# A change to a kernel

A Trainium2 kernel in raw Bass. Each change is traced through the code before it is run; then its result is given, and at the end why.

## The inputs

From the reference program:

~~~python
kernel_name = 'mk_flamingo_gated_d1_seqx_r2_133ca2'
~~~

The reference program's inputs, by name, type and shape:

~~~text
x: float32 [16, 512, 512]
ctx_1024: float32 [16, 512, 512]
mask_SxS2_bk0: bool [512, 512]
g_xattn: float32 [1]
g_ffn: float32 [1]
L0_xattn_Wq: float32 [512, 16, 32]
L0_xattn_Wk: float32 [512, 4, 32]
L0_xattn_Wv: float32 [512, 4, 32]
L0_xattn_Wo: float32 [128, 512]
L0_ffn_gate_w: float32 [512, 8]
L0_ffn_gate_b: float32 [8]
L0_ffn_w1: float32 [8, 512, 2048]
L0_ffn_b1: float32 [8, 2048]
L0_ffn_w2: float32 [8, 2048, 512]
L0_ffn_b2: float32 [8, 512]
~~~

## The kernel

This version passes the check below. Parts that the changes do not touch are left out, as marked.

~~~python
from contextlib import ExitStack
import numpy as np
import concourse.bass as bass
from concourse import mybir
ALU = mybir.AluOpType
ACT = mybir.ActivationFunctionType
AX = mybir.AxisListType
F32 = mybir.dt.float32
F32R = mybir.dt.float32r
I32 = mybir.dt.int32
U32 = mybir.dt.uint32
U8 = mybir.dt.uint8
P = 128
BATCHES, S, D = 16, 512, 512
TOKENS = BATCHES * S
NT = S // P
ND = D // P
QH, KVH, HD = 16, 4, 32
G = QH // KVH
PARTS = P // HD
UNITS = NT * KVH
E, TOP_K, FF = 8, 2, 2048
NF = FF // P
CAP = int(1.25 * TOKENS / E)
CT = CAP // P
ROWS = TOKENS + CAP
EPS = 1e-5
SCALE = float(HD) ** -0.5
MASKED = -3.0e38
FAR = 65536.0
def since(eng, sem, count, passed=None):
    if isinstance(count, int):
        if count > 0:
            eng.wait_ge(sem, count)
    else:
        eng.wait_ge(sem, count)
        if passed is not None:
            eng.sem_inc(passed, 1)
def product(nc, out, w_hi, w_lo, x_hi, x_lo, start, stop):
    nc.tensor.matmul(out, w_lo, x_hi, start=start, stop=False)
    nc.tensor.matmul(out, w_hi, x_lo, start=False, stop=False)
    return nc.tensor.matmul(out, w_hi, x_hi, start=False, stop=stop)
def attention_phase(nc, a):
    with ExitStack() as ctx:
        def sb(name, shape, dt=F32):
            return ctx.enter_context(nc.sbuf_tensor(name, shape, dt))
        def ps(name, shape):
            return ctx.enter_context(nc.psum_tensor(name, shape, F32))
        def sem(name):
            return ctx.enter_context(nc.semaphore(name))
        ident = sb("ident", [P, P])
        upto = sb("upto", [P, P])
        ones = sb("ones", [P, P])
# ... lines 54 to 66 left out
        gate_w = sb("gate_w", [P, ND, E])
        gate_b = sb("gate_b", [P, E])
# ... lines 69 to 80 left out
        stats = sb("stats", [P, NT, 6])
        mean_var = sb("mean_var", [P, NT, 2])
# ... lines 83 to 91 left out
        x_again = sb("x_again", [P, 2, D])
        x2 = sb("x2", [P, 2, D])
        stats2 = sb("stats2", [P, 6])
# ... lines 95 to 98 left out
        xn2T = sb("xn2T", [P, ND, P])
        logits = sb("logits", [P, NT, E])
# ... lines 101 to 103 left out
        chosen = sb("chosen", [P, TOP_K, NT, E])
        either = sb("either", [P, NT, E])
        before = sb("before", [P, E])
        counted = sb("counted", [P, E])
        gap = sb("gap", [P, NT])
        ratio = sb("ratio", [P, NT])
        denom = sb("denom", [P, NT])
# ... lines 111 to 120 left out
        a_ps = ps("a_ps", [P, 2, S])
        y_ps = ps("y_ps", [P, S])
        o_bank = ps("o_bank", [P, S])
        o_ps, oT_ps, rank_ps = o_bank[:, 0:P], y_ps[:, 0:P], y_ps[:, 0:NT * E]
        passed = sem("passed")
        weights_in = sem("weights_in")
        consts_set = sem("consts_set")
# ... lines 128 to 135 left out
        again_in = [sem(f"again_in{i}") for i in range(2)]
        x2_out = [sem(f"x2_out{i}") for i in range(2)]
        xn2_out = [sem(f"xn2_out{i}") for i in range(2)]
        routed = sem("routed")
        stats_set = sem("stats_set")
        aggr_set = sem("aggr_set")
        ln_step = sem("ln_step")
        xn_set = sem("xn_set")
        a_made = sem("a_made")
        a_hi = sem("a_hi")
        a_lo = sem("a_lo")
# ... lines 147 to 158 left out
        y_made = sem("y_made")
        x2_set = sem("x2_set")
        stats2_set = sem("stats2_set")
        aggr2_set = sem("aggr2_set")
        ln2_step = sem("ln2_step")
        xn2_set = sem("xn2_set")
        xn2T_made = sem("xn2T_made")
        xn2T_set = sem("xn2T_set")
        logits_made = sem("logits_made")
        logits_set = sem("logits_set")
        gate_step = sem("gate_step")
        gate_pool = sem("gate_pool")
        ratio_set = sem("ratio_set")
        ranked = sem("ranked")
        before_step = sem("before_step")
        info_step = sem("info_step")
        A_STEPS = [("c", 0), ("c", 1), ("c", 2), ("c", 3), ("k", 0), ("v", 0),
                   ("x", 0), ("x", 1), ("x", 2), ("x", 3), ("q", 0)]
        NA = len(A_STEPS)
        LO_AT = {j: n for n, j in enumerate(j for j, (what, _) in enumerate(A_STEPS) if what != "v")}
        NLO = len(LO_AT)
        J_K, J_V, J_Q = 4, 5, 10
        LOADS = 9
        NCONST = 13
        NTABLES = 2 * (ROWS - TOKENS) // P + 1
        GD, GP = 11, 5
        RING = [("A", 0), ("A", 1), ("X", 1), ("A", 2), ("A", 3), ("A", 4), ("A", 5), ("X", 2), ("A", 6),
                ("A", 7), ("A", 8), ("A", 9), ("X", 3), ("A", 10), ("X", 0)]
        def ring_bank(user, par):
            return a_ps[:, (RING.index(user) + par) % 2]
        def ring_par(q, pp):
            return pp if q == 0 else 1 - pp
        def ring_free(eng, user, b):
            r = RING.index(user) - 2
            while isinstance(b, int) and RING[r % len(RING)][0] == "A" and b + r // len(RING) + 1 >= BATCHES:
                r -= 2
            of = b + r // len(RING)
            if isinstance(of, int) and of < -1:
                return
            what, k = RING[r % len(RING)]
            if what == "A":
                n = of + 1
                since(eng, a_hi, n * NA + k + 1)
                since(eng, a_lo, n * NLO + sum(j <= k for j in LO_AT))
            else:
                since(eng, logits_set, (of if k == 0 else of - 1) * NT + k + 1)
        x_v = a["x"].rearrange("b (t p) d -> b p t d", p=P)
        c_v = a["ctx"].rearrange("b (t p) d -> b p t d", p=P)
        x_t = a["x"].rearrange("b (t p) d -> (b t) p d", p=P)
        out_t = a["out"].rearrange("(n p) d -> n p d", p=P)
        tab_t = a["xn2_table"].rearrange("(n p) d -> n p d", p=P)
        def bodies(emit, eng):
            emit(-1, 1, False, False, True)
            emit(0, 0, True, False, True)
            with eng.Fori(0, (BATCHES - 4) // 2) as i:
                emit(i * 2 + 1, 1, True, True, True)
                emit(i * 2 + 2, 0, True, True, True)
            emit(BATCHES - 3, 1, True, True, True)
            emit(BATCHES - 2, 0, True, True, True)
            emit(BATCHES - 1, 1, True, True, False)
            emit(BATCHES, 0, False, True, False)
        def due(slot, b, par, main, prev, n, first, every=1):
            for at, bb, pp, live in ((slot, b, par, main), (slot + UNITS, b - 1, 1 - par, prev)):
                k, rest = divmod(at - first, every)
                if live and rest == 0 and 0 <= k < n:
                    return k, bb, pp
            return None
# ... lines 226 to 273 left out
            def stack(n, par, to, of, parts, j, done):
                since(sp, a_hi, n * NA + j + 1, passed)
                since(sp, a_lo, n * NLO + LO_AT[j] + 1, passed)
                for g, part in enumerate(parts):
                    for h in range(KVH):
                        sp.dma_start(to[par][g * HD:(g + 1) * HD, h, :].bitcast(F32),
                                     of[part][h * HD:(h + 1) * HD, :].bitcast(F32)).then_inc(done, 16)
# ... lines 281 to 285 left out
        def _(pool):
# ... lines 287 to 308 left out
            def layernorm_scale(r, sh, mean, var, half, chain, done):
                nc.gpsimd.tensor_scalar(r, var, EPS, None, ALU.add).then_inc(chain, 1)
                nc.gpsimd.tensor_scalar(sh, mean, -1.0, None, ALU.mult).then_inc(chain, 1)
                since(pool, chain, done + 2, passed)
                nc.gpsimd.tensor_tensor(r, r, half, ALU.pow).then_inc(chain, 1)
                since(pool, chain, done + 3, passed)
                nc.gpsimd.tensor_tensor(sh, sh, r, ALU.mult).then_inc(chain, 1)
                since(pool, chain, done + 4, passed)
            def emit(b, par, main, prev, nxt):
                n = b + 1
                for s in range(UNITS):
                    if s == 4 and nxt:
# ... lines 321 to 327 left out
                        for t in range(NT):
                            nc.gpsimd.tensor_scalar(xn[:, t], x_sb[:, t], rstd[:, t:t + 1], shift[:, t:t + 1],
                                                    ALU.mult, ALU.add).then_inc(xn_set, 1)
                    if it := due(s, b, par, main, prev, NT, 10, 4):
                        q, bb, _ = it
                        m = bb * NT + q
                        since(pool, aggr2_set, m + 1, passed)
# ... lines 335 to 339 left out
                        nc.gpsimd.tensor_scalar(xn2[:, q % 2], x2[:, q % 2], rstd2[:], shift2[:],
                                                ALU.mult, ALU.add).then_inc(xn2_set, 1)
                    if it := due(s, b, par, main, prev, 1, 28):
                        _, bb, _ = it
                        since(pool, gate_step, (bb + 1) * GD + 4, passed)
                        nc.gpsimd.tensor_tensor(either[:], chosen[:, 0], chosen[:, 1], ALU.add).then_inc(gate_pool, 1)
                        nc.gpsimd.tensor_copy(counted[:], before[:]).then_inc(gate_pool, 1)
                        nc.gpsimd.tensor_tensor(gap[:], best[:, :, 1], best[:, :, 0], ALU.subtract)\
                            .then_inc(gate_pool, 1)
                        since(pool, gate_pool, bb * GP + 3, passed)
                        for t in range(NT):
                            nc.gpsimd.tensor_tensor(before[:], before[:], either[:, t], ALU.add)\
                                .then_inc(before_step, 1)
                            since(pool, before_step, bb * NT + t + 1, passed)
                    if it := due(s, b, par, main, prev, 1, 30):
# ... lines 355 to 358 left out
                        nc.gpsimd.tensor_scalar(info[:, 0, :, 1].bitcast(F32), share[:], g_tanh[:, 1:2], None,
                                                ALU.mult).then_inc(info_step, 1)
                        nc.gpsimd.tensor_tensor(ratio[:], ratio[:], share[:], ALU.mult).then_inc(gate_pool, 1)
                        since(pool, gate_pool, bb * GP + 4, passed)
                        nc.gpsimd.tensor_scalar(info[:, 1, :, 1].bitcast(F32), ratio[:], g_tanh[:, 1:2], None,
                                                ALU.mult).then_inc(info_step, 1)
                        since(pool, info_step, bb * 4 + 4, passed)
                        nc.gpsimd.tensor_scalar(token_f[:], token_f[:], float(S), None, ALU.add).then_inc(gate_pool, 1)
                    if it := due(s, b, par, main, prev, 1, 31):
                        _, bb, _ = it
                        since(pool, gate_step, (bb + 1) * GD + GD, passed)
                        for k in range(TOP_K):
                            for t in range(NT):
                                nc.gpsimd.indirect_dma_start(
                                    out=a["slot_table"], out_offset=bass.IndirectOffsetOnAxis(
                                        ap=slot_i[:, k, t:t + 1], axis=0),
                                    in_=info[:, k, t, :], in_offset=None,
                                    bounds_check=E * CAP - 1, oob_is_err=False).then_inc(routed, 16)
                        since(pool, routed, (bb + 1) * (TOP_K * NT * 16), passed)
            bodies(emit, pool)
        @block.scalar
        def _(act):
            act.wait_ge(weights_in, 16 * LOADS)
            nc.scalar.activation(g_tanh[:], g_raw[:], ACT.Tanh).then_inc(tanh_set, 1)
            def emit(b, par, main, prev, nxt):
                n = b + 1
                for s in range(UNITS):
# ... lines 386 to 389 left out
                                             scale=-1.0, accum_out=row_sum[:, u:u + 1]).then_inc(exped, 1)
                    if nxt and s < NA:
                        what, k = A_STEPS[s]
                        bank = ring_bank(("A", s), par)
                        act.wait_ge(a_made, n * NA + s + 1)
                        if what in "cx":
                            since(act, a_made, (n - 1) * NA + (J_V if what == "c" else J_Q) + 1)
# ... lines 397 to 399 left out
                        else:
                            since(act, k_stacked if what == "k" else q_stacked, n * (PARTS * KVH * 16))
                            to = (k_flat if what == "k" else q_flat)[0][:]
                        nc.scalar.activation(to, bank, ACT.Copy).then_inc(a_hi, 1)
                    if it := due(s, b, par, main, prev, NT, 8, 4):
                        q, bb, _ = it
                        act.wait_ge(oT_made, bb * NT + q + 1)
                        since(act, y_made, bb * NT + q)
                        nc.scalar.activation(oT_hi[:], oT_ps, ACT.Copy).then_inc(oT_hi_set, 1)
                    if it := due(s, b, par, main, prev, NT, 13, 4):
                        q, bb, pp = it
                        act.wait_ge(xn2T_made, bb * NT + q + 1)
                        since(act, logits_made, bb * NT + q)
                        nc.scalar.activation(xn2T[:].rearrange("p c t -> p (c t)"), ring_bank(("X", q), ring_par(q, pp)),
                                             ACT.Copy).then_inc(xn2T_set, 1)
                    if (it := due(s, b, par, main, prev, UNITS, 2)) and it[0] % 2 == 1:
                        u, bb, _ = it
                        act.wait_ge(turned, bb * UNITS + u + 1)
                        since(act, weighed, bb * UNITS + u - 1)
                        nc.scalar.activation(pT_sb[:, 1], pT_ps[:, 1], ACT.Copy).then_inc(pT_odd, 1)
                    if it := due(s, b, par, main, prev, 1, 29):
                        _, bb, _ = it
                        act.wait_ge(gate_pool, bb * GP + 3)
                        nc.scalar.activation(ratio[:], gap[:], ACT.Exp).then_inc(ratio_set, 1)
            bodies(emit, act)
        @block.vector
        def _(dve):
            prep = [0]
            def then(ins):
                prep[0] += 1
                ins.then_inc(prep_step, 1)
                dve.wait_ge(prep_step, prep[0])
# ... lines 432 to 451 left out
            def emit(b, par, main, prev, nxt):
                n = b + 1
                for s in range(UNITS):
# ... lines 455 to 462 left out
                            o_sb[:].rearrange("p (h e) -> p h e", h=KVH),
                            o_ps.rearrange("p (h e) -> p h e", h=KVH),
                            inv_sum[:].unsqueeze(2).to_broadcast([P, KVH, HD]), ALU.mult).then_inc(o_set, 1)
                    if main:
                        q, h = divmod(s, KVH)
                        since(dve, scored, b * UNITS + s + 1, passed)
                        since(dve, turned, b * UNITS + s - 3, passed)
                        nc.vector.tensor_tensor_reduce(probs[:, s % 4], score_ps[:, s % 2], mask_bias[:, q], -SCALE,
                                                       1e30, ALU.add, ALU.min, row_min[:, s % 4]).then_inc(masked, 1)
                    if nxt and s in LO_AT:
                        what, k = A_STEPS[s]
# ... lines 474 to 476 left out
                        else:
                            hi, lo = hi[:], lo[:]
                        dve.wait_ge(a_hi, n * NA + s + 1)
                        nc.vector.tensor_tensor(lo, ring_bank(("A", s), par), hi.bitcast(F32), ALU.subtract)\
                            .then_inc(a_lo, 1)
                    if it := due(s, b, par, main, prev, NT, 8, 4):
                        q, bb, _ = it
                        dve.wait_ge(oT_hi_set, bb * NT + q + 1)
                        nc.vector.tensor_tensor(oT_lo[:], oT_ps, oT_hi[:].bitcast(F32), ALU.subtract)\
                            .then_inc(oT_lo_set, 1)
                    if (it := due(s, b, par, main, prev, UNITS, 2)) and it[0] % 2 == 0:
                        u, bb, _ = it
                        dve.wait_ge(turned, bb * UNITS + u + 1)
                        since(dve, weighed, bb * UNITS + u - 1)
                        nc.vector.tensor_copy(pT_sb[:, 0], pT_ps[:, 0]).then_inc(pT_even, 1)
                    if it := due(s, b, par, main, prev, NT, 10, 4):
                        q, bb, _ = it
                        m = bb * NT + q
                        dve.wait_ge(y_made, m + 1)
                        dve.wait_ge(again_in[q % 2], (bb * 2 + q // 2 + 1) * 16)
                        since(dve, x2_out[q % 2], (bb * 2 + q // 2) * 16)
                        since(dve, xn2_set, m - 1)
                        nc.vector.tensor_tensor(x2[:, q % 2], y_ps[:], x_again[:, q % 2], ALU.add).then_inc(x2_set, 1)
                        dve.wait_ge(x2_set, m + 1)
                        nc.vector.bn_stats(stats2[:], x2[:, q % 2]).then_inc(stats2_set, 1)
                        since(dve, stats2_set, m + 1, passed)
                        since(dve, ln2_step, m * 4, passed)
                        nc.vector.bn_aggr(mean_var2[:], stats2[:]).then_inc(aggr2_set, 1)
                    if nxt and s < NT:
                        dve.wait_ge(x_in, (n + 1) * 16)
                        nc.vector.bn_stats(stats[:, s], x_sb[:, s]).then_inc(stats_set, 1)
                        since(dve, stats_set, n * NT + s + 1, passed)
                        since(dve, ln_step, n * 4, passed)
                        nc.vector.bn_aggr(mean_var[:, s], stats[:, s]).then_inc(aggr_set, 1)
                    if it := due(s, b, par, main, prev, NT, 14, 4):
                        q, bb, pp = it
                        dve.wait_ge(logits_made, bb * NT + q + 1)
                        nc.vector.tensor_tensor(logits[:, q], ring_bank(("X", q), ring_par(q, pp))[:, 0:E], gate_b[:],
                                                ALU.add).then_inc(logits_set, 1)
                    if it := due(s, b, par, main, prev, 1, 27):
                        _, bb, _ = it
                        g = (bb + 1) * GD
                        since(dve, logits_set, (bb + 1) * NT, passed)
                        for t in range(NT):
                            last = nc.vector.max(best[:, t], logits[:, t])
                        last.then_inc(gate_step, 1)
                        since(dve, gate_step, g + 1, passed)
                        for t in range(NT):
                            last = nc.vector.max_index(best_no[:, t], best[:, t], logits[:, t])
                        last.then_inc(gate_step, 1)
                        dve.wait_ge(gate_step, g + 2)
                        nc.vector.tensor_copy(best_f[:], best_no[:, :, 0:TOP_K]).then_inc(gate_step, 1)
                        dve.wait_ge(gate_step, g + 3)
                        for k in range(TOP_K):
                            last = nc.vector.tensor_tensor(
                                chosen[:, k], expert_no[:].unsqueeze(1).to_broadcast([P, NT, E]),
                                best_f[:, :, k:k + 1].to_broadcast([P, NT, E]), ALU.is_equal)
                        last.then_inc(gate_step, 1)
                    if it := due(s, b, par, main, prev, 1, 30):
                        _, bb, _ = it
                        g = (bb + 1) * GD
                        dve.wait_ge(ratio_set, bb + 1)
                        nc.vector.tensor_scalar(denom[:], ratio[:], 1.0, None, ALU.add).then_inc(gate_step, 1)
                        dve.wait_ge(gate_step, g + 5)
                        nc.vector.reciprocal(share[:], denom[:]).then_inc(gate_step, 1)
                    if it := due(s, b, par, main, prev, 1, 31):
                        _, bb, _ = it
                        g = (bb + 1) * GD
                        dve.wait_ge(ranked, bb + 1)
                        ranks = rank_ps.rearrange("p (t e) -> p t e", e=E)
                        nc.vector.tensor_tensor(slot_e[:], ranks, slot_base[:].unsqueeze(1).to_broadcast([P, NT, E]),
                                                ALU.add)
                        nc.vector.tensor_scalar(over_e[:], ranks, float(CAP), FAR, ALU.is_gt, ALU.mult)\
                            .then_inc(gate_step, 1)
                        dve.wait_ge(gate_step, g + 7)
                        nc.vector.tensor_tensor(slot_e[:], slot_e[:], over_e[:], ALU.add).then_inc(gate_step, 1)
                        dve.wait_ge(gate_step, g + 8)
                        for k in range(TOP_K):
                            last = nc.vector.tensor_tensor(picked[:, k], chosen[:, k], slot_e[:], ALU.mult)
                        last.then_inc(gate_step, 1)
                        dve.wait_ge(gate_step, g + 9)
                        nc.vector.tensor_reduce(slot_f[:], picked[:], AX.X, ALU.add).then_inc(gate_step, 1)
                        dve.wait_ge(gate_step, g + 10)
                        nc.vector.tensor_copy(slot_i[:], slot_f[:]).then_inc(gate_step, 1)
            bodies(emit, dve)
        @block.tensor
        def _(pe):
            pe.wait_ge(prepared, 1)
            pe.wait_ge(consts_set, NCONST)
            def turn(to, of):
                return nc.tensor.transpose(to, of, ident[:])
            def prepare(n, par, j):
                what, k = A_STEPS[j]
                bank = ring_bank(("A", j), 1 - par)
                ring_free(pe, ("A", j), n - 1)
                if what in "cx":
                    if what == "c":
                        pe.wait_ge(ctx_in, (n + 1) * 16)
                    else:
                        pe.wait_ge(xn_set, (n + 1) * NT)
                    of = ctx_sb if what == "c" else xn
                    for t in range(NT):
                        last = turn(bank[:, t * P:(t + 1) * P], of[:, t, k * P:(k + 1) * P])
                else:
                    through = 4 if what in "kv" else 10
                    pe.wait_ge(a_hi, n * NA + through)
                    pe.wait_ge(a_lo, n * NLO + sum(i < through for i in LO_AT))
                    w_hi, w_lo = w_split[what]
                    x_hi, x_lo = xT if what == "q" else cT
                    if what == "v":
                        for t in range(NT):
                            for c in range(ND):
                                last = product(nc, bank[:, t * P:(t + 1) * P], x_hi[:, c, t * P:(t + 1) * P],
                                               x_lo[:, c, t * P:(t + 1) * P], w_hi[:, c], w_lo[:, c],
                                               c == 0, c == ND - 1)
                    else:
                        for c in range(ND):
                            last = product(nc, bank, w_hi[:, c], w_lo[:, c], x_hi[:, c], x_lo[:, c],
                                           c == 0, c == ND - 1)
                last.then_inc(a_made, 1)
            def emit(b, par, main, prev, nxt):
                n = b + 1
                for s in range(UNITS):
                    if main:
# ... lines 601 to 605 left out
                        nc.tensor.matmul(score_ps[:, s % 2], q_stack[par][:, h, q * P:(q + 1) * P], k_stack[par][:, h],
                                         start=True, stop=True).then_inc(scored, 1)
                    if nxt and s < NA:
                        prepare(n, 1 - par, s)
# ... lines 610 to 616 left out
                    if it := due(s, b, par, main, prev, NT, 8, 4):
                        q, bb, _ = it
                        m = bb * NT + q
                        pe.wait_ge(o_set, m + 1)
                        since(pe, x2_set, m)
                        if q == 2:
                            since(pe, gate_step, bb * GD + 7)
                        turn(oT_ps, o_sb[:]).then_inc(oT_made, 1)
                    if it := due(s, b, par, main, prev, NT, 9, 4):
                        q, bb, _ = it
                        m = bb * NT + q
                        pe.wait_ge(oT_hi_set, m + 1)
                        pe.wait_ge(oT_lo_set, m + 1)
                        product(nc, y_ps[:], oT_hi[:], oT_lo[:], wo_hi[:], wo_lo[:], True, True).then_inc(y_made, 1)
                    if it := due(s, b, par, main, prev, NT, 13, 4):
                        q, bb, pp = it
                        bank = ring_bank(("X", q), ring_par(q, pp))
                        pe.wait_ge(xn2_set, bb * NT + q + 1)
                        ring_free(pe, ("X", q), b)
                        for c in range(ND):
                            last = turn(bank[:, c * P:(c + 1) * P], xn2[:, q % 2, c * P:(c + 1) * P])
                        last.then_inc(xn2T_made, 1)
                    if it := due(s, b, par, main, prev, NT, 14, 4):
                        q, bb, pp = it
                        pe.wait_ge(xn2T_set, bb * NT + q + 1)
                        to = ring_bank(("X", q), ring_par(q, pp))[:, 0:E]
                        for c in range(ND):
                            last = nc.tensor.matmul(to, xn2T[:, c], gate_w[:, c],
                                                    start=(c == 0), stop=(c == ND - 1))
                        last.then_inc(logits_made, 1)
                    if it := due(s, b, par, main, prev, 1, 31):
                        _, bb, _ = it
                        pe.wait_ge(gate_pool, bb * GP + 3)
                        pe.wait_ge(x2_set, (bb + 1) * NT + (2 if main else 0))
                        for t in range(NT):
                            to = rank_ps[:, t * E:(t + 1) * E]
                            nc.tensor.matmul(to, upto[:], either[:, t], start=True, stop=False)
                            for e in range(t):
                                nc.tensor.matmul(to, ones[:], either[:, e], start=False, stop=False)
                            last = nc.tensor.matmul(to, ones[:], counted[:], start=False, stop=True)
                        last.then_inc(ranked, 1)
                    if it := due(s, b, par, main, prev, UNITS, 3):
                        u, bb, pp = it
                        q, h = divmod(u, KVH)
                        pe.wait_ge(pT_odd if u % 2 else pT_even, bb * (UNITS // 2) + u // 2 + 1)
                        if u == 0:
                            pe.wait_ge(a_hi, bb * NA + J_V + 1)
                        if h == 0:
                            since(pe, o_set, bb * NT + q)
# ... lines 666 to 671 left out
def expert_phase(nc, a):
    with ExitStack() as ctx:
        def sb(name, shape, dt=F32):
            return ctx.enter_context(nc.sbuf_tensor(name, shape, dt))
        def ps(name, shape):
            return ctx.enter_context(nc.psum_tensor(name, shape, F32))
        def sem(name):
            return ctx.enter_context(nc.semaphore(name))
        BLOCKS = [(0, 4), (4, 7), (7, 10)]
        NB = len(BLOCKS)
        STEPS = NB * NF
        WIDE = max(t1 - t0 for t0, t1 in BLOCKS)
# ... lines 684 to 700 left out
        y_ps = ps("y2_ps", [P, WIDE, D])
        t_ps = ps("t_ps", [P, 2, D])
        passed = sem("passed2")
# ... lines 704 to 721 left out
        y_made = sem("y2_made")
# ... lines 723 to 728 left out
        def block_of(t):
            return next(i for i, (t0, t1) in enumerate(BLOCKS) if t0 <= t < t1)
        TURNS = {4: (0, 7), 7: (0, 8), 10: (0, 9), 19: (1, 0), 22: (1, 1), 25: (1, 2), 28: (1, 3),
                 35: (1, 4), 38: (1, 5), 41: (1, 6)}
        EARLY = 7
        AHEAD = 3
        def turn_at(g, e, last):
            if g in TURNS:
                later, t = TURNS[g]
                if not (later and last):
                    return e + later, t
            return None
        def refills_at(g, e, first, last):
            if first and g + AHEAD < NF:
                return e, g + AHEAD
            if not first and g < 2:
                return e, NF - 2 + g
            if not last and g >= STEPS - NF + 2:
                return e + 1, g - (STEPS - NF + 2)
            return None
        def experts(emit, eng):
            emit(0, True, False)
            with eng.Fori(1, E - 1) as e:
                emit(e, False, False)
            emit(E - 1, False, True)
        def uses(i, e, blk):
            return e * sum(i < t1 - t0 for t0, t1 in BLOCKS) + sum(i < t1 - t0 for t0, t1 in BLOCKS[:blk])
# ... lines 756 to 758 left out
            def stage(e, f):
                since(sp, w_lo_set, e * NF + f - 1, passed)
                sp.dma_start(staged[:, f % 2, 0:D].rearrange("p (c m) -> p c m", c=ND), w1_v[e, f])\
                    .then_inc(staged_in[f % 2], 16)
                sp.dma_start(staged[:, f % 2, D:2 * D], w2_v[e, f]).then_inc(staged_in[f % 2], 16)
# ... lines 764 to 791 left out
            def gather(e, t):
                since(pool, take_in, (e + 1) * 16, passed)
                since(pool, x_turned, e * CT + t - 1, passed)
                nc.gpsimd.indirect_dma_start(
                    out=x_rows[:, t % 2], out_offset=None, in_=a["xn2_table"],
                    in_offset=bass.IndirectOffsetOnAxis(ap=take[:, t, 0:1], axis=0)).then_inc(gathered[t % 2], 16)
            for t in range(EARLY + 2):
                gather(0, t)
            def emit(e, first, last):
                for g in range(STEPS):
                    if of := turn_at(g, e, last):
                        ee, t = of
                        if t + 2 < CT:
                            gather(ee, t + 2)
                        elif not last:
                            gather(ee + 1, t + 2 - CT)
                    if g % NF == 2 and (g > 2 or not first):
                        scatter_block(*((e, g // NF - 1) if g > 2 else (e - 1, NB - 1)))
            def scatter_block(e, blk):
                t0, t1 = BLOCKS[blk]
                since(pool, give_in, (e + 1) * 16, passed)
                if blk == 0:
                    for i in range(WIDE):
                        since(pool, added[i], uses(i, e, 0) * 16, passed)
                for i in range(t1 - t0):
                    since(pool, y_weighed, e * CT + t0 + i + 1, passed)
                    nc.gpsimd.indirect_dma_start(
                        out=a["out"], out_offset=bass.IndirectOffsetOnAxis(ap=give[:, t0 + i, 0:1], axis=0),
                        in_=y_sb[:, i], in_offset=None, compute_op=ALU.add).then_inc(added[i], 16)
# ... lines 821 to 826 left out
            def x_high(e, t):
                act.wait_ge(x_turned, e * CT + t + 1)
                since(act, h_made, (e - 1) * STEPS + NF * (block_of(t) + 1))
                nc.scalar.activation(xT_hi[:, t].rearrange("p c t -> p (c t)"), t_ps[:, t % 2], ACT.Copy)\
                    .then_inc(xT_hi_set, 1)
            def w_high(e, f):
                act.wait_ge(staged_in[f % 2], (e * (NF // 2) + f // 2 + 1) * 32)
                since(act, stepped, (e - 1) * STEPS + (NB - 1) * NF + f + 1)
                nc.scalar.activation(w_hi[:, f], staged[:, f % 2], ACT.Copy).then_inc(w_hi_set, 1)
            def weigh_block(e, blk):
                t0, t1 = BLOCKS[blk]
                act.wait_ge(give_in, (e + 1) * 16)
                for i in range(t1 - t0):
                    act.wait_ge(y_set, e * CT + t0 + i + 1)
                    nc.scalar.activation(y_sb[:, i], y_sb[:, i], ACT.Copy,
                                         scale=give[:, t0 + i, 1:2].bitcast(F32)).then_inc(y_weighed, 1)
# ... lines 843 to 868 left out
            def x_low(e, t):
                dve.wait_ge(xT_hi_set, e * CT + t + 1)
                nc.vector.tensor_tensor(xT_lo[:, t].rearrange("p c t -> p (c t)"), t_ps[:, t % 2],
                                        xT_hi[:, t].rearrange("p c t -> p (c t)").bitcast(F32), ALU.subtract)\
                    .then_inc(xT_lo_set, 1)
            def w_low(e, f):
                dve.wait_ge(w_hi_set, e * NF + f + 1)
                nc.vector.tensor_tensor(w_lo[:, f], staged[:, f % 2], w_hi[:, f].bitcast(F32), ALU.subtract)\
                    .then_inc(w_lo_set, 1)
            def bias_block(e, blk):
                t0, t1 = BLOCKS[blk]
                dve.wait_ge(b2_in, (e + 1) * 16)
                for i in range(t1 - t0):
                    if t0 + i < t1 - 1:
                        dve.wait_ge(y_made, e * (CT - NB) + t0 - blk + i + 1)
                    else:
                        dve.wait_ge(stepped, e * STEPS + (blk + 1) * NF)
                    since(dve, added[i], uses(i, e, blk) * 16)
                    nc.vector.tensor_tensor(y_sb[:, i], y_ps[:, i], b2[:], ALU.add).then_inc(y_set, 1)
# ... lines 888 to 914 left out
            def turn(e, t):
                pe.wait_ge(gathered[t % 2], (e * (CT // 2) + t // 2 + 1) * 16)
                since(pe, xT_lo_set, e * CT + t - 1)
                for c in range(ND):
                    last = nc.tensor.transpose(t_ps[:, t % 2, c * P:(c + 1) * P], x_rows[:, t % 2, c * P:(c + 1) * P],
                                               ident[:])
                last.then_inc(x_turned, 1)
# ... lines 922 to 950 left out
            def emit(e, first, last):
                for g in range(STEPS):
                    first_product(e, g)
                    if of := turn_at(g, e, last):
                        turn(*of)
                    if g > 0:
                        second_product(e, g - 1)
                    elif not first:
                        second_product(e - 1, STEPS - 1)
            experts(emit, pe)
            second_product(E - 1, STEPS - 1)
TABLE_KIND = "Internal"
def build(nc, a):
    attention_phase(nc, a)
    expert_phase(nc, a)
_INS = {"x": "x", "ctx": "ctx_1024", "mask": "mask_SxS2_bk0", "g_xattn": "g_xattn", "g_ffn": "g_ffn",
# ... lines 967 to 969 left out
def kernel(**inputs):
# ... lines 971 to 974 left out
    for name, of in _INS.items():
        v = np.ascontiguousarray(inputs[of])
        arrays[f"in_{name}"] = v
        a[name] = nc.dram_tensor(f"in_{name}", v.shape, mybir.dt.from_np(v.dtype), kind="ExternalInput").ap()
    a["out"] = nc.dram_tensor("out_rows", [ROWS, D], F32, kind="ExternalOutput").ap()
    a["xn2_table"] = nc.dram_tensor("xn2_table", [ROWS, D], F32, kind=TABLE_KIND).ap()
    a["slot_table"] = nc.dram_tensor("slot_table", [E * CAP, 2], I32, kind=TABLE_KIND).ap()
# ... lines 982 to 985 left out
~~~

## The check

Each version is built for the chip and then run in the instruction-level simulator with its race detector on. The run must end, and the outputs must be finite and agree with the reference within bounds. A version can fail by a data race, a semaphore race, a deadlock, NaN or inf, wrong values, a read of memory that it has not written, or a refusal by the build. The simulator fills memory that was never written with NaN and refuses most reads of bytes that still belong to an earlier tile.

## Change 1, to the kernel above

~~~diff
--- before.py
+++ after.py
@@ -104,7 +104,7 @@
         chosen = sb("chosen", [P, TOP_K, NT, E])
         either = sb("either", [P, NT, E])
         before = sb("before", [P, E])
-        counted = sb("counted", [P, E])
+        prior = sb("prior", [P, NT, E])
         gap = sb("gap", [P, NT])
         ratio = sb("ratio", [P, NT])
         denom = sb("denom", [P, NT])
@@ -121,7 +121,7 @@
         a_ps = ps("a_ps", [P, 2, S])
         y_ps = ps("y_ps", [P, S])
         o_bank = ps("o_bank", [P, S])
-        o_ps, oT_ps, rank_ps = o_bank[:, 0:P], y_ps[:, 0:P], y_ps[:, 0:NT * E]
+        o_ps, oT_ps, logit_ps = o_bank[:, 0:P], y_ps[:, 0:P], y_ps[:, 0:E]
         passed = sem("passed")
         weights_in = sem("weights_in")
         consts_set = sem("consts_set")
@@ -183,25 +183,28 @@
         NTABLES = 2 * (ROWS - TOKENS) // P + 1
         GD, GP = 11, 5
         RING = [("A", 0), ("A", 1), ("X", 1), ("A", 2), ("A", 3), ("A", 4), ("A", 5), ("X", 2), ("A", 6),
-                ("A", 7), ("A", 8), ("A", 9), ("X", 3), ("A", 10), ("X", 0)]
-        def ring_bank(user, par):
-            return a_ps[:, (RING.index(user) + par) % 2]
-        def ring_par(q, pp):
-            return pp if q == 0 else 1 - pp
+                ("A", 7), ("A", 8), ("A", 9), ("X", 3), ("A", 10), ("X", 0), ("R", 0)]
+        assert len(RING) % 2 == 0
+        def ring_bank(user):
+            return a_ps[:, RING.index(user) % 2]
         def ring_free(eng, user, b):
-            r = RING.index(user) - 2
-            while isinstance(b, int) and RING[r % len(RING)][0] == "A" and b + r // len(RING) + 1 >= BATCHES:
+            r = RING.index(user)
+            while True:
                 r -= 2
-            of = b + r // len(RING)
-            if isinstance(of, int) and of < -1:
-                return
-            what, k = RING[r % len(RING)]
+                what, k = RING[r % len(RING)]
+                of = b + r // len(RING)
+                if isinstance(of, int) and of < -1:
+                    return
+                seq = {"A": of + 1, "X": of if k == 0 else of - 1, "R": of - 1}[what]
+                if not isinstance(seq, int) or 0 <= seq < BATCHES:
+                    break
             if what == "A":
-                n = of + 1
-                since(eng, a_hi, n * NA + k + 1)
-                since(eng, a_lo, n * NLO + sum(j <= k for j in LO_AT))
+                since(eng, a_hi, seq * NA + k + 1)
+                since(eng, a_lo, seq * NLO + sum(j <= k for j in LO_AT))
+            elif what == "X":
+                since(eng, xn2T_set, seq * NT + k + 1)
             else:
-                since(eng, logits_set, (of if k == 0 else of - 1) * NT + k + 1)
+                since(eng, gate_step, (seq + 1) * GD + 7)
         x_v = a["x"].rearrange("b (t p) d -> b p t d", p=P)
         c_v = a["ctx"].rearrange("b (t p) d -> b p t d", p=P)
         x_t = a["x"].rearrange("b (t p) d -> (b t) p d", p=P)
@@ -328,7 +331,7 @@
                         for t in range(NT):
                             nc.gpsimd.tensor_scalar(xn[:, t], x_sb[:, t], rstd[:, t:t + 1], shift[:, t:t + 1],
                                                     ALU.mult, ALU.add).then_inc(xn_set, 1)
-                    if it := due(s, b, par, main, prev, NT, 10, 4):
+                    if it := due(s, b, par, main, prev, NT, 11, 4):
                         q, bb, _ = it
                         m = bb * NT + q
                         since(pool, aggr2_set, m + 1, passed)
@@ -343,12 +346,13 @@
                         _, bb, _ = it
                         since(pool, gate_step, (bb + 1) * GD + 4, passed)
                         nc.gpsimd.tensor_tensor(either[:], chosen[:, 0], chosen[:, 1], ALU.add).then_inc(gate_pool, 1)
-                        nc.gpsimd.tensor_copy(counted[:], before[:]).then_inc(gate_pool, 1)
+                        nc.gpsimd.tensor_copy(prior[:, 0], before[:]).then_inc(gate_pool, 1)
                         nc.gpsimd.tensor_tensor(gap[:], best[:, :, 1], best[:, :, 0], ALU.subtract)\
                             .then_inc(gate_pool, 1)
                         since(pool, gate_pool, bb * GP + 3, passed)
                         for t in range(NT):
-                            nc.gpsimd.tensor_tensor(before[:], before[:], either[:, t], ALU.add)\
+                            nc.gpsimd.tensor_tensor(prior[:, t + 1] if t < NT - 1 else before[:], prior[:, t],
+                                                    either[:, t], ALU.add)\
                                 .then_inc(before_step, 1)
                             since(pool, before_step, bb * NT + t + 1, passed)
                     if it := due(s, b, par, main, prev, 1, 30):
@@ -390,7 +394,7 @@
                                              scale=-1.0, accum_out=row_sum[:, u:u + 1]).then_inc(exped, 1)
                     if nxt and s < NA:
                         what, k = A_STEPS[s]
-                        bank = ring_bank(("A", s), par)
+                        bank = ring_bank(("A", s))
                         act.wait_ge(a_made, n * NA + s + 1)
                         if what in "cx":
                             since(act, a_made, (n - 1) * NA + (J_V if what == "c" else J_Q) + 1)
@@ -410,8 +414,8 @@
                         q, bb, pp = it
                         act.wait_ge(xn2T_made, bb * NT + q + 1)
                         since(act, logits_made, bb * NT + q)
-                        nc.scalar.activation(xn2T[:].rearrange("p c t -> p (c t)"), ring_bank(("X", q), ring_par(q, pp)),
-                                             ACT.Copy).then_inc(xn2T_set, 1)
+                        nc.scalar.activation(xn2T[:].rearrange("p c t -> p (c t)"), ring_bank(("X", q)), ACT.Copy)\
+                            .then_inc(xn2T_set, 1)
                     if (it := due(s, b, par, main, prev, UNITS, 2)) and it[0] % 2 == 1:
                         u, bb, _ = it
                         act.wait_ge(turned, bb * UNITS + u + 1)
@@ -463,6 +467,14 @@
                             o_sb[:].rearrange("p (h e) -> p h e", h=KVH),
                             o_ps.rearrange("p (h e) -> p h e", h=KVH),
                             inv_sum[:].unsqueeze(2).to_broadcast([P, KVH, HD]), ALU.mult).then_inc(o_set, 1)
+                    if it := due(s, b, par, main, prev, NT, 10, 4):
+                        q, bb, _ = it
+                        m = bb * NT + q
+                        dve.wait_ge(y_made, m + 1)
+                        dve.wait_ge(again_in[q % 2], (bb * 2 + q // 2 + 1) * 16)
+                        since(dve, x2_out[q % 2], (bb * 2 + q // 2) * 16)
+                        since(dve, xn2_set, m - 1)
+                        nc.vector.tensor_tensor(x2[:, q % 2], y_ps[:], x_again[:, q % 2], ALU.add).then_inc(x2_set, 1)
                     if main:
                         q, h = divmod(s, KVH)
                         since(dve, scored, b * UNITS + s + 1, passed)
@@ -477,42 +489,39 @@
                         else:
                             hi, lo = hi[:], lo[:]
                         dve.wait_ge(a_hi, n * NA + s + 1)
-                        nc.vector.tensor_tensor(lo, ring_bank(("A", s), par), hi.bitcast(F32), ALU.subtract)\
+                        nc.vector.tensor_tensor(lo, ring_bank(("A", s)), hi.bitcast(F32), ALU.subtract)\
                             .then_inc(a_lo, 1)
                     if it := due(s, b, par, main, prev, NT, 8, 4):
                         q, bb, _ = it
                         dve.wait_ge(oT_hi_set, bb * NT + q + 1)
                         nc.vector.tensor_tensor(oT_lo[:], oT_ps, oT_hi[:].bitcast(F32), ALU.subtract)\
                             .then_inc(oT_lo_set, 1)
+                    if nxt and 1 <= s <= NT:
+                        since(dve, stats_set, n * NT + s, passed)
+                        since(dve, ln_step, n * 4, passed)
+                        nc.vector.bn_aggr(mean_var[:, s - 1], stats[:, s - 1]).then_inc(aggr_set, 1)
+                    if it := due(s, b, par, main, prev, NT, 10, 4):
+                        q, bb, _ = it
+                        dve.wait_ge(x2_set, bb * NT + q + 1)
+                        nc.vector.bn_stats(stats2[:], x2[:, q % 2]).then_inc(stats2_set, 1)
                     if (it := due(s, b, par, main, prev, UNITS, 2)) and it[0] % 2 == 0:
                         u, bb, _ = it
                         dve.wait_ge(turned, bb * UNITS + u + 1)
                         since(dve, weighed, bb * UNITS + u - 1)
                         nc.vector.tensor_copy(pT_sb[:, 0], pT_ps[:, 0]).then_inc(pT_even, 1)
+                    if it := due(s, b, par, main, prev, NT, 15, 4):
+                        q, bb, _ = it
+                        dve.wait_ge(logits_made, bb * NT + q + 1)
+                        nc.vector.tensor_tensor(logits[:, q], logit_ps, gate_b[:], ALU.add).then_inc(logits_set, 1)
                     if it := due(s, b, par, main, prev, NT, 10, 4):
                         q, bb, _ = it
                         m = bb * NT + q
-                        dve.wait_ge(y_made, m + 1)
-                        dve.wait_ge(again_in[q % 2], (bb * 2 + q // 2 + 1) * 16)
-                        since(dve, x2_out[q % 2], (bb * 2 + q // 2) * 16)
-                        since(dve, xn2_set, m - 1)
-                        nc.vector.tensor_tensor(x2[:, q % 2], y_ps[:], x_again[:, q % 2], ALU.add).then_inc(x2_set, 1)
-                        dve.wait_ge(x2_set, m + 1)
-                        nc.vector.bn_stats(stats2[:], x2[:, q % 2]).then_inc(stats2_set, 1)
                         since(dve, stats2_set, m + 1, passed)
                         since(dve, ln2_step, m * 4, passed)
                         nc.vector.bn_aggr(mean_var2[:], stats2[:]).then_inc(aggr2_set, 1)
                     if nxt and s < NT:
                         dve.wait_ge(x_in, (n + 1) * 16)
                         nc.vector.bn_stats(stats[:, s], x_sb[:, s]).then_inc(stats_set, 1)
-                        since(dve, stats_set, n * NT + s + 1, passed)
-                        since(dve, ln_step, n * 4, passed)
-                        nc.vector.bn_aggr(mean_var[:, s], stats[:, s]).then_inc(aggr_set, 1)
-                    if it := due(s, b, par, main, prev, NT, 14, 4):
-                        q, bb, pp = it
-                        dve.wait_ge(logits_made, bb * NT + q + 1)
-                        nc.vector.tensor_tensor(logits[:, q], ring_bank(("X", q), ring_par(q, pp))[:, 0:E], gate_b[:],
-                                                ALU.add).then_inc(logits_set, 1)
                     if it := due(s, b, par, main, prev, 1, 27):
                         _, bb, _ = it
                         g = (bb + 1) * GD
@@ -543,7 +552,7 @@
                         _, bb, _ = it
                         g = (bb + 1) * GD
                         dve.wait_ge(ranked, bb + 1)
-                        ranks = rank_ps.rearrange("p (t e) -> p t e", e=E)
+                        ranks = ring_bank(("R", 0))[:, 0:NT * E].rearrange("p (t e) -> p t e", e=E)
                         nc.vector.tensor_tensor(slot_e[:], ranks, slot_base[:].unsqueeze(1).to_broadcast([P, NT, E]),
                                                 ALU.add)
                         nc.vector.tensor_scalar(over_e[:], ranks, float(CAP), FAR, ALU.is_gt, ALU.mult)\
@@ -567,7 +576,7 @@
                 return nc.tensor.transpose(to, of, ident[:])
             def prepare(n, par, j):
                 what, k = A_STEPS[j]
-                bank = ring_bank(("A", j), 1 - par)
+                bank = ring_bank(("A", j))
                 ring_free(pe, ("A", j), n - 1)
                 if what in "cx":
                     if what == "c":
@@ -619,8 +628,7 @@
                         m = bb * NT + q
                         pe.wait_ge(o_set, m + 1)
                         since(pe, x2_set, m)
-                        if q == 2:
-                            since(pe, gate_step, bb * GD + 7)
+                        since(pe, logits_set, m - 1)
                         turn(oT_ps, o_sb[:]).then_inc(oT_made, 1)
                     if it := due(s, b, par, main, prev, NT, 9, 4):
                         q, bb, _ = it
@@ -630,31 +638,29 @@
                         product(nc, y_ps[:], oT_hi[:], oT_lo[:], wo_hi[:], wo_lo[:], True, True).then_inc(y_made, 1)
                     if it := due(s, b, par, main, prev, NT, 13, 4):
                         q, bb, pp = it
-                        bank = ring_bank(("X", q), ring_par(q, pp))
+                        bank = ring_bank(("X", q))
                         pe.wait_ge(xn2_set, bb * NT + q + 1)
                         ring_free(pe, ("X", q), b)
                         for c in range(ND):
                             last = turn(bank[:, c * P:(c + 1) * P], xn2[:, q % 2, c * P:(c + 1) * P])
                         last.then_inc(xn2T_made, 1)
-                    if it := due(s, b, par, main, prev, NT, 14, 4):
-                        q, bb, pp = it
+                    if it := due(s, b, par, main, prev, NT, 15, 4):
+                        q, bb, _ = it
                         pe.wait_ge(xn2T_set, bb * NT + q + 1)
-                        to = ring_bank(("X", q), ring_par(q, pp))[:, 0:E]
+                        y_count = bb * NT + q + 2
+                        pe.wait_ge(x2_set, min(y_count, BATCHES * NT) if isinstance(y_count, int) else y_count)
                         for c in range(ND):
-                            last = nc.tensor.matmul(to, xn2T[:, c], gate_w[:, c],
+                            last = nc.tensor.matmul(logit_ps, xn2T[:, c], gate_w[:, c],
                                                     start=(c == 0), stop=(c == ND - 1))
                         last.then_inc(logits_made, 1)
                     if it := due(s, b, par, main, prev, 1, 31):
                         _, bb, _ = it
-                        pe.wait_ge(gate_pool, bb * GP + 3)
-                        pe.wait_ge(x2_set, (bb + 1) * NT + (2 if main else 0))
-                        for t in range(NT):
-                            to = rank_ps[:, t * E:(t + 1) * E]
-                            nc.tensor.matmul(to, upto[:], either[:, t], start=True, stop=False)
-                            for e in range(t):
-                                nc.tensor.matmul(to, ones[:], either[:, e], start=False, stop=False)
-                            last = nc.tensor.matmul(to, ones[:], counted[:], start=False, stop=True)
-                        last.then_inc(ranked, 1)
+                        pe.wait_ge(before_step, bb * NT + NT)
+                        ring_free(pe, ("R", 0), b)
+                        to = ring_bank(("R", 0))[:, 0:NT * E]
+                        nc.tensor.matmul(to, upto[:], either[:].rearrange("p t e -> p (t e)"), start=True, stop=False)
+                        nc.tensor.matmul(to, ones[:], prior[:].rearrange("p t e -> p (t e)"), start=False, stop=True)\
+                            .then_inc(ranked, 1)
                     if it := due(s, b, par, main, prev, UNITS, 3):
                         u, bb, pp = it
                         q, h = divmod(u, KVH)
~~~

### Trace

1. Hunks in order.
- `counted` [P,E] becomes `prior` [P,NT,E].
- `rank_ps` goes; `logit_ps = y_ps[:, 0:E]` shares the `y_ps` bank with `oT_ps` and the y product.
- `RING` gains ("R",0), 16 entries, bank fixed by index; `ring_free` is rewritten: X frees on `xn2T_set`, R on `gate_step`.
- Pool: ln2 step moves from 10 to 11; `prior` chain replaces `counted`.
- ACT: new `ring_bank` calls.
- DVE: the x2 add moves to the front of its slot; `bn_stats`/`bn_aggr` are split; the logits add moves to 15 and reads `logit_ps`; `ranks` read from the R bank.
- PE: oT waits `logits_set, m - 1`; the logits matmul moves to 15 with an `x2_set` wait; ranks become two matmuls.

2. Slot map. `due(..., first, 4)` puts item q at virtual slot first+4q; 16 and above falls in the next body. oT: 8,12,16,20. y: 9,13,17,21. x2 add: 10,14,18,22. ln2: 11,15,19,23. X turn: 13,17,21,25. Logits: 15,19,23,27. R: 31. With m = bb*4+q, the next batch's oT0 is at 24, y0 at 25, x2 add at 26.

3. Ring order on PE in one body: A0(0), A1(1), X1(1), A2, A3, A4, A5(5), X2(5), A6 to A9(9), X3(9), A10(10), X0(13), R(15). This matches `RING`. Banks: index 0 A0, 2 X1, 4 A3, 6 A5, 8 A6, 10 A8, 12 X3, 14 X0 on bank 0; index 1 A1, 3 A2, 5 A4, 7 X2, 9 A7, 11 A9, 13 A10, 15 R on bank 1. An even length keeps parity across bodies.

4. `ring_free` by hand, body b.
- A0: r=-2 gives X0, of=b-1, waits `xn2T_set >= (b-1)*4+1`, the ACT copy at slot 13 of body b-1, the only reader of an X bank now.
- A1: r=-1 gives R, of=b-1, seq=b-2, waits `gate_step >= (b-1)*11+7`. R in body b-1 has bb=b-2, g=(b-1)*11; the count g+7 comes from the `over_e` instruction, the second reader of `ranks`.
- Is the first reader (`slot_e`, no increment) covered? The Trainium skill, "PSUM — Partial Sum Buffer", gives the VectorE queue as strict FIFO, and the increment is attached to the later engine instruction reading the same bank.
- A3 (index 4): X1, of=b, seq=b-1, waits (b-1)*4+2. X1 in body b has bb=b-1. Correct.
- R: A10, seq=b+1, waits `a_hi >= (b+1)*11+11`, `a_lo >= (b+1)*10+10`, produced at slot 10 of body b.
- X3 (index 12): A8, k=8, `a_lo` count 8 (indices 0-4, 6-8). Correct.

5. Edges of the ring.
- Body -1: A0 has of=-2, returns. A3: X1 with seq=-2 is skipped, then A0 seq 0, waits `a_hi >= 1`, `a_lo >= 1`.
- Body 0: A0: X0 of=-1, seq=-1 skipped; X3 seq=-2 skipped; A8 seq 0. A1: R seq=-2 skipped, A10 seq 0.
- Body 1 (loop, i=0): A1 waits `gate_step >= 7` although no R ran in body 0. The offset (bb+1)*GD implies a start value of 11 set in lines left out, which are not shown. Is the true previous user, A10 of n=1, ordered? DVE's A0 low part of body 1 follows it, but PE's A1 waits for none of that in `ring_free`.
- Looking for another wait: PE at slot 0 of body 1 issues scores of batch 1, which need `q_stack`; `stack` waits `a_hi >= n*NA+j+1` and `a_lo >= n*NLO+LO_AT[j]+1` before its DMAs. The PE wait for those DMAs is in lines 601 to 605, left out. Independently, PE at slot 13 of body 0 waits `xn2_set >= 1`, which follows the DVE x2 add at slot 10.
- That add now precedes the A10 low part in slot 10. However Pool waits `aggr2_set >= 1`, and `bn_aggr(mean_var2...)` is issued after the A10 low part on DVE, which itself waited `a_hi`. So `xn2_set >= 1` comes after both A10 readers. The gap is covered.
- Body 15 (nxt False): X1 skips A0 seq 16, takes X0 seq 14, waits 57. X2 skips A4, A2, A1, takes R of=14, seq 13, waits 14*11+7. R skips A's to X2 seq 14, waits 59.
- Body 16: X1 skips A0 (17), X0 seq 15, waits 61. X2 reaches R seq 14. X3 reaches X1 seq 15, 62. R reaches X2 seq 15, 63. All are produced earlier in slot order.

6. The `y_ps` bank. PE sequence: oT(m+1), y(m+1), logits(m), oT(m+2).
- logits(m) waits `x2_set >= m+2`: the read of y(m+1) is finished. For m=0: slot 15 against the add at 14. For q=3: slot 27 against 26. For m=63: min(65,64)=64. For m=59 in body 15: 61, produced at slot 10 of body 15 since main holds. Body 14 is integer, loop bodies stay below 64.
- oT(m) waits `logits_set >= m-1`, that is logits(m-2) read. oT(2) at slot 16 against logits(0) at 15; oT(4) at 24 against logits(2) at 23. m=0,1 have nothing before. In the loop `since` waits on a register count, positive there.
- y(m) follows oT(m) and waits both oT readers.
- oT(m) waits `x2_set >= m`, unchanged.
- ACT's oT copy (m+2) follows `oT_made`, after the logits(m) read; DVE's logits read follows `logits_made`, after x2(m+1), after y, after the ACT copy. No two engines meet in the bank.
- The removed `gate_step` and `x2_set` waits guarded ranks in `y_ps`, which left it.

7. Cycles? Slot 11 of a body: PE logits(q=3) needs `xn2T_set` from slot 9 and x2 from slot 10. DVE slot 27 issues the logits add before `since(dve, logits_set, (bb+1)*NT)` in program order. At slot 13 PE waits `xn2_set` from Pool slot 11; ACT waits `logits_made >= m`, logits(m-1) at virtual slot 11+4q. At DVE slot 10 the add waits y from PE slot 9, which needs `oT_lo_set` from slot 8, and `xn2_set >= m-1` from two items back. Pool at slot 4 takes the aggregates, the last now at DVE slot 4; DVE slot 4 before it needs `y_made` nothing new and `oT_hi_set` from ACT slot 4, behind PE slot 4, which needs `xn_set` only from A6 at slot 6. Every wait points backward.

8. DVE splits. `bn_aggr(mean_var[:, s-1])` waits `stats_set >= n*4+s` and `ln_step`. `bn_stats(stats2)` waits `x2_set`; its overwrite of `stats2` after the previous `bn_aggr` is ordered through `xn2_set >= m-1`only two back, but PE's y(m) chain and FIFO put four slots of DVE work and waited instructions between. The logits add for q=0 overwrites `logits` after `max_index`, with `gate_step` waits between on DVE.

9. `prior`. `prior[:,0]` is written before `since(pool, gate_pool, bb*GP+3)`; t=0..2 write `prior[:,1..3]`, t=3 writes `before`, each followed by a `before_step` wait. PE waits `before_step >= bb*4+4`, covering `either` and all `prior`. The next overwrite waits `gate_step >= (bb+2)*11+4`, after DVE passed `ranked`. Values: ones·prior[t] equals ones·(counted + either[0..t-1]), as before. Output 32 columns, first matmul `start=True`, as "PSUM — Partial Sum Buffer" of the Trainium skill requires; operands are contiguous fp32 SBUF.

10. Weighing. No certain fault was found. The riskiest new access is the logits matmul into `y_ps`, closed by `pe.wait_ge(x2_set, ...)` before it and `since(pe, logits_set, m - 1)` after it. Next is A1 in body 1, covered through `aggr2_set` and `xn2_set`. The forecast is a pass.

Verdict before the run: it passes the check (chance of passing: 72 in 100).

### Result

The version failed with a data race.

~~~text
PsumBankConflict: PSUM bank conflict (core 0): PE WRITE(y_ps) and the earlier DVE READ(y_ps) both use PSUM bank 6, partitions 0-31, and nothing orders them: the earlier instruction is DVE instruction #1689 and engine PE is only synchronized with DVE instructions through #1688.
Prior Instruction I-4075 : DVE TensorTensor wait:S[logits_made]>=63 out=[dt.float32@logits_set+16:[[32, 128], [1, 8]]] in=[dt.float32@y_ps_set:[[512, 128], [1, 8]], dt.float32@gate_b_set:[[8, 128], [1, 8]]] op=AluOpType.add  update:S[logits_set]++1
Current Instruction I-7033 :  PE Matmult wait:S[x2_set]>=64 out=[dt.float32@y_ps_set:[[512, 128], [1, 8]]] in=[dt.float32@gate_w_set:[[32, 128], [1, 8]], dt.float32@xn2T_set:[[512, 128], [1, 128]]] start_tensor_calc=True stop_tensor_calc=False tile_size=(128, 128) tile_position=(0, 0) 
~~~

## Trying a fix

The message sets the PE logits matmul that waits `x2_set` >= 64 against the DVE logits add that waited `logits_made` >= 63. These are m=63 and m=62, both on `logit_ps` in the `y_ps` bank. For smaller m, `turn(oT_ps, ...)` of item m+1 stands between the two matmuls and waits `logits_set` >= m, which covers the read of m-1. Item 64 does not exist, so nothing supplies `logits_set` >= 63. The clamped `x2_set` wait covers only the x2 add of m=63, in slot 6 of body 16. The chain through `xn2T_set` reaches `bn_aggr` of that slot, while the m=62 logits add follows in slot 7. Moving the logits into `y_ps` set this off. With the logits kept in the `y_ps` bank, a repair must order every logits matmul after the preceding logits read; a wait at that matmul does so for the tail as well.

~~~diff
--- before.py
+++ after.py
@@ -648,4 +648,5 @@
                         q, bb, _ = it
                         pe.wait_ge(xn2T_set, bb * NT + q + 1)
+                        since(pe, logits_set, bb * NT + q)
                         y_count = bb * NT + q + 2
                         pe.wait_ge(x2_set, min(y_count, BATCHES * NT) if isinstance(y_count, int) else y_count)
~~~

At m=63 the added wait asks for `logits_set` >= 63, the increment of exactly the DVE add named in the message. It adds no deadlock: that add belongs to virtual slot 23 and the matmul to 27, and the next increment needs this matmul, so it is ordered after the wait. At m=0 the integer count is zero and `since` emits nothing. Only the final ranking remains behind the failing point, and its `ring_free` counts hold, so a second hidden fault is the smaller risk. Chance of passing: 89 in 100.

The patched version passed the check.

The run confirms that the added `logits_set` wait closes the reported conflict; the patched version was not run on a chip. The patch cures the fault and keeps the change whole. For m below 63 the order already held through `oT_ps`, so the wait matters only for the last item. "Only the final ranking remains behind the failing point" is false: the call `expert_phase(nc, a)` also follows.

## Why change 1 failed

The rule is that a write to a PSUM bank must be ordered after every earlier read by another engine of that bank in the same 32-partition quadrant. In the original kernel the logits sat in a ring bank, and `ring_free` waited on `logits_set`.

A chip is exposed too (not run). The Trainium skill, "PSUM — Partial Sum Buffer", states that two engines on one bank and quadrant at once raise a collision error and that readers get wrong data.

The trace in hindsight. Step 6 went wrong. It computed "For m=63: min(65,64)=64" and checked only that the read of y was finished. It then concluded "No two engines meet in the bank", which is false.

The step took the sequence "oT(m+1), y(m+1), logits(m), oT(m+2)" for every item and never asked what orders logits(m) after the read of logits(m-1) once the items run out. The slots listed in step 2, set beside each other, show it: x2 add at 22, logits add of q=2 at 23, logits matmul of q=3 at 27.

Step 10 named the right access but called it closed by `pe.wait_ge(x2_set, ...)`, which the clamp weakens on the last item.

Step 8 closed the `stats2` overwrite on FIFO order and distance; the count it gives for it, `xn2_set >= m-1`, reaches only the `bn_aggr` of two items back, as the step itself says, while the `x2_set` wait it also names covers the previous one, since its increment comes from a DVE add issued after that `bn_aggr`. The patched version keeps those lines, which settles nothing about the chip.

To carry over. When a wait count is clamped for the last item of a pipeline that reuses a PSUM bank, list every earlier read of that bank by another engine and check that the clamped count, or some other wait before the write, still covers each. A count covers a read when its increment comes from that read or from something ordered after it. Check as well whether a step of the next item, absent at the tail, supplied the order.
